# A change to a kernel

A Trainium2 kernel in raw Bass. Each change is traced through the code before it is run; then its result is given, and at the end why.

## The inputs

From the reference program:

~~~python
kernel_name = 'mk_xattn_ffn_d2_seqx_r8_8dd846'
~~~

The reference program's inputs, by name, type and shape:

~~~text
x: float32 [8, 128, 128]
ctx_1024: float32 [8, 77, 128]
L0_ffn_q_w: float32 [128, 128]
L0_ffn_q_b: float32 [128]
L0_ffn_k_w: float32 [128, 64]
L0_ffn_k_b: float32 [64]
L0_ffn_v_w: float32 [128, 64]
L0_ffn_v_b: float32 [64]
L0_ffn_o_w: float32 [128, 128]
L0_ffn_o_b: float32 [128]
L0_ffn_router_w: float32 [128, 8]
L0_ffn_router_b: float32 [8]
L0_ffn_w1: float32 [8, 128, 256]
L0_ffn_b1: float32 [8, 256]
L0_ffn_w2: float32 [8, 256, 128]
L0_ffn_b2: float32 [8, 128]
L1_xattn_w_sim: float32 [384]
L1_xattn_b_sim: float32 [1]
L1_xattn_W_qv: float32 [512, 128]
L1_xattn_b_qv: float32 [128]
L1_ffn_Wr: float32 [8, 128]
L1_ffn_W1: float32 [8, 128, 512]
L1_ffn_b1: float32 [8, 512]
L1_ffn_W2: float32 [8, 512, 128]
L1_ffn_b2: float32 [8, 128]
~~~

## The kernel

This version passes the check below. Parts that the changes do not touch are left out, as marked.

~~~python
import concourse.bass as bass
from concourse import mybir
from contextlib import ExitStack
FP32 = mybir.dt.float32
FP32R = mybir.dt.float32r
BF16 = mybir.dt.bfloat16
U32 = mybir.dt.uint32
ALU = mybir.AluOpType
ACT = mybir.ActivationFunctionType
AX = mybir.AxisListType
P = 128
D = 128
S = 128
BATCH = 8
CTX = 77
HALF = 4
NHALF = BATCH // HALF
UNITS = ((0, HALF), (HALF, HALF // 2), (HALF + HALF // 2, HALF // 2))
T = HALF * S
HEADS = 16
KPH = 4
LAT = HEADS * KPH
HD = D // HEADS
E0 = 8
# ... lines 25 to 32 left out
GROUPS = 4
LANES = 4
ROWS = 32
USED = TERMS * KPH
FRONT = ((0, 2), (2, 2), (4, 4))
BANK_A, BANK_B = (5, 2, 6), (7, 3, 4)
NFRONT = len(FRONT)
ROW_BANKS = (0, 1, 7, 5)
PARTS = 3
MUSED = PARTS * GROUPS
MROWS = P
def build(nc, x, ctx_in, q_w, q_b, k_w, k_b, v_w, v_b, o_w, o_b, router_w, router_b, w1, b1, w2, b2,
          w_sim, b_sim, w_qv, b_qv, wr, fw1, fb1, fw2, fb2, out):
    stack = ExitStack()
    with stack:
        def sb(name, shape, dt=FP32):
            return stack.enter_context(nc.sbuf_tensor(name, shape, dt))
# ... lines 50 to 54 left out
        xn = [sb(f"xn{i}", [P, BATCH, D]) for i in range(3)] + [x1]
        stats = sb("stats", [P, 4, BATCH, 6])
        mv = sb("mv", [P, 4, BATCH, 2])
        veps = sb("veps", [P, 4, BATCH])
        lnv = sb("lnv", [P, 4, BATCH])
        rstd = sb("rstd", [P, 4, BATCH])
# ... lines 61 to 67 left out
        sc = [sb("sc", [P, BATCH, CTX])] * 2
        pr = [sb("pr", [P, BATCH, CTX])] * 2
        mx = [sb(f"mx{i}", [P, BATCH]) for i in range(2)]
        rs = [sb(f"rs{i}", [P, BATCH]) for i in range(2)]
        rr = [sb(f"rr{i}", [P, BATCH]) for i in range(2)]
        pT = [sb("pT", [CTX, NHALF, T])] * 2
        wqk = sb("wqk", [D, 2 * LAT])
        qw_full = sb("qw_full", [D, D])
        wv = sb("wv", [D, LAT])
        vb = sb("vb", [P, LAT])
        qk = sb("qk", [P, NHALF, T])
        res1 = sb("res1", [P, NHALF, T])
        part = sb("part", [P, PARTS, BATCH * S], BF16)
        qbd = [sb(f"qbd{i}", [P, GROUPS, LANES, T], BF16) for i in range(NHALF)]
        kst = [sb(f"kst{i}", [P, GROUPS, T], BF16) for i in range(NHALF)]
        pexp = sb("pexp", [P, 3, LANES * S])
# ... lines 84 to 93 stand in the diff
        nmax = sb("nmax", [P, BATCH, GROUPS, LANES])
        nres1 = sb("nres1", [P, BATCH, GROUPS, LANES])
        DIAG = MROWS + MUSED
        spare = xn[2][:, :, :].rearrange("p b d -> p (b d)")
        msp = spare.bitcast(BF16)[:, 0:2 * LANES * DIAG].rearrange("p (a c) -> p a c", a=2)
        mT = sb("mT", [MROWS, 2, LANES, S], BF16)
        selg = sb("selg", [MROWS, GROUPS, S], BF16)
        selg_m = spare[:, LANES * DIAG:LANES * DIAG + MROWS].rearrange("p (g c) -> p g c", g=GROUPS)
        selg_c = sb("selg_c", [MROWS, GROUPS])
        rden = sb("rden", [P, 2, S])
        wo = sb("wo", [P, D])
        mla_hi = sb("mla_hi", [D, NHALF, T], FP32R)
        mla_lo = sb("mla_lo", [D, NHALF, T], FP32R)
        rw = sb("rw", [D, E0])
        rb = sb("rb", [P, E0])
        iota = sb("iota", [P, E0])
        lg = sb("lg", [P, BATCH, E0])
        ex = sb("ex", [P, BATCH, E0])
        pb = sb("pb", [P, BATCH, E0])
# ... lines 113 to 118 stand in the diff
        top = sb("top", [P, BATCH, 8])
        topi = sb("topi", [P, BATCH, 8], U32)
        topf = sb("topf", [P, BATCH, 2])
        eq = sb("eq", [P, 2, BATCH, E0])
        comb = sb("comb", [P, BATCH, E0])
        combT = sb("combT", [E0, NHALF, T])
# ... lines 125 to 132 left out
        flat = lambda v: v[:, :, :].rearrange("p h t -> p (h t)")
# ... lines 134 to 143 left out
        x2b = xn[0]
        wrn = sb("wrn", [E1, D])
        wrT = sb("wrT", [D, E1])
        f1s = sb("f1s", [D, F1 * P])
        f1_hi = sb("f1_hi", [D, F1 * P], FP32R)
        f1_lo = sb("f1_lo", [D, F1 * P], FP32R)
# ... lines 150 to 155 left out
        x3b = xn[2]
        ident = sb("ident", [P, P])
        identb = sb("identb", [P, P], BF16)
        selden = sb("selden", [P, P])
        ones = sb("ones", [P, P])
        NROW = E0 * F0 + F1 + 3 + 1 + 1
        R_FB1, R_SIM, R_OB, R_QK = E0 * F0, E0 * F0 + F1, E0 * F0 + F1 + 3, E0 * F0 + F1 + 4
        rows = sb("rows", [NROW, P])
        cols = sb("cols", [P, NROW])
# ... lines 165 to 176 stand in the diff
            h1_ps gelu_ok h2_ps moe_acc
            sr_ps sr_ok sim_ps sc1_ok sim_sub pr1_ok pn1_ok pT1_ps pT1_ok hq_ps hq_ok hh_ok
            mxT_ps nbm_ok eps_ok power_ok bex_ok batt_ok bT_ps bT_ok hb_ps hb_ok w14_ok x2b_ok qv_ps x3_ok
            x4hi_ok x4lo_ok l7_ps l7_sub ex7_ok p7_ok x3b_ok f1_ps g_ok f2_ps y_ok stored
            dve_step act_step pool_step""".split()
        s = {n: sem(n) for n in names}
        def counter(eng, steps):
            done = [0]
            def did(ins):
                ins.then_inc(steps, 1)
                done[0] += 1
                return done[0]
            def after(n):
                eng.wait_ge(steps, n)
# ... lines 191 to 193 left out
        def fseqs(u):
            return slice(FRONT[u][0], sum(FRONT[u]))
# ... lines 196 to 208 left out
        def sums(k):
            return sum(UNITS[j // E0][1] for j in range(k))
        def wide(t):
            return lambda n: t.unsqueeze(2).to_broadcast([t.shape[0], t.shape[1], n])
        def h1_bank(k, c):
            if k % 2 == 0 or k >= 2 * E0:
                return c
            return (6 if k < E0 else 4) + c
        block = stack.enter_context(nc.Block())
        def stages_of(text):
# ... lines 219 to 224 stand in the diff
            rows:0 rows:1 p1_qk:1 selg rows:2 rows:3
        """)
        LEAD = 6
        steps = BATCH * GROUPS
        meanwhile = {
            ('s1', (0, 1)): "p1_split:1 p1_scores:2",
            ('s1', (0, 3)): "p1_parts:1 p1_soft:2 p1_pT:2",
            ('s1', (1, 0)): "p1_v:1 p1_av:2",
            ('s2', (0, 0)): "p1_ln:2",
            ('s2', (0, 1)): "p1_norm1:2 p1_T2:2",
            ('s2', (0, 2)): "p1_qk:2 p1_split:2",
            ('s2', (0, 3)): "p1_parts:2 p1_v:2",
            ('s2', (4, 2)): "ctxw:0",
            ('av', (4, 1)): "ctxw:1",
            ('s2', (5, 1)): "oproj:0",
            ('av', (5, 2)): "router:0",
            ('av', (6, 1)): "combine:0",
            ('s2', (7, 0)): "p4_ctx:0",
            ('s2', (7, 2)): "p4_ctx:1",
            ('s2', (7, 3)): "cT:0",
# ... lines 245 to 290 left out
        def run(stages):
            for name, args in plan:
                if name in stages:
                    stages[name](*args)
        @block.sync
        def _(sp):
# ... lines 297 to 302 left out
            sp.dma_start(wqk[:, LAT:2 * LAT], k_w).then_inc(s["qkw_in"], 16)
            sp.dma_start(wv[:, :], v_w).then_inc(s["vw_in"], 16)
            sp.dma_start(vb[:, :], v_b.partition_broadcast(P)).then_inc(s["vw_in"], 16)
# ... lines 306 to 314 left out
            for dst, src in small:
                sp.dma_start(dst, src).then_inc(s["small_in"], 16)
            sp.dma_start(bsim[:, :], b_sim.partition_broadcast(P)).then_inc(s["sim_in"], 16)
            sp.dma_start(wrn[:, :], wr).then_inc(s["wr_in"], 16)
            sp.wait_ge(s["wo_zero"], 1)
            ow = o_w[0:LAT, :].rearrange("(g j v) d -> j g v d", g=GROUPS, j=LANES)
            for j in range(LANES):
                sp.dma_start(wo[ROWS * j:ROWS * j + LAT // LANES, :],
                             ow[j]).then_inc(s["ow_in"], 16)
            sp.dma_start(w1s[:, :, :], w1.rearrange("e p f -> p e f")).then_inc(s["w1_in"], 16)
            sp.dma_start(rw[:, :], router_w).then_inc(s["w1_in"], 16)
            sp.dma_start(rb[:, :], router_b.partition_broadcast(P)).then_inc(s["w1_in"], 16)
            sp.dma_start(w2s[:, :, :], w2.rearrange("e (c p) d -> p (e c) d", c=F0)).then_inc(s["w2_in"], 16)
            sp.dma_start(b2s[:, :], b2).then_inc(s["w2_in"], 16)
            def parts(u):
                h, c, n = u // 2, ftoks(u), FRONT[u][1] * S
                sp.wait_ge(s["part_ok"], u + 1)
                for q, r, m in Q_RUNS:
                    sp.dma_start(scratch_q[:, r:r + m, c],
                                 part[0:LAT, q:q + 1, c].to_broadcast([LAT, m, n])).then_inc(s[f"parts_out{u}"], 16)
                for q, r, m in K_RUNS:
# ... lines 336 to 345 stand in the diff
                    rows_ = slice(ROWS * j, ROWS * j + USED)
                    sq = scratch_q[:, :, c].rearrange("(g j k) r n -> j (k r) g n", g=GROUPS, j=LANES)[j]
                    sk = scratch_k[:, :, c].rearrange("(g j k) r n -> j (k r) g n", g=GROUPS, j=LANES)[j]
                    sp.dma_start(kst[h][rows_, :, d], sk).then_inc(s[f"stack_in{u}"], 16)
                    sp.dma_start(qbd[h][rows_, :, j, d], sq).then_inc(s[f"stack_in{u}"], 16)
                if u < NFRONT - 1:
                    return
                sp.dma_start(wqv[:, :, :], w_qv.rearrange("(k p) d -> p k d", k=4)).then_inc(s["qv_in"], 16)
                sp.dma_start(bqv[:, :], b_qv.partition_broadcast(P)).then_inc(s["qv_in"], 16)
                sp.dma_start(f1s[:, :], fw1[EID]).then_inc(s["f_in"], 16)
                sp.dma_start(f2s[:, :, :], fw2[EID].rearrange("(c p) d -> p c d", c=F1)).then_inc(s["f_in"], 16)
                sp.dma_start(fb2s[:, :], fb2[EID].partition_broadcast(P)).then_inc(s["f_in"], 16)
            def store(u):
                sp.wait_ge(s["y_ok"], through(u))
                sp.dma_start(out.rearrange("b t d -> t b d")[:, seqs(u), :], y[:, seqs(u), :]).then_inc(s["stored"], 16)
            run({"p1_parts": parts, "p5_end": store})
            sp.wait_ge(s["stored"], 16 * len(UNITS))
        @block.gpsimd
        def _(pool):
# ... lines 365 to 367 left out
            pool.affine_select(out=ident[:, :], in_=ident[:, :], compare_op=ALU.not_equal, fill=1.0, base=0,
                               pattern=[[-1, P]], channel_multiplier=1).then_inc(s["ident_ok"], 1)
            pool.memset(eps[:, :], LN_EPS).then_inc(s["eps_ok"], 1)
            pool.memset(wo[:, :], 0.0).then_inc(s["wo_zero"], 1)
            def clear(flat):
                n, step = flat.shape[1], 1024
                for i in range(0, n, step):
                    last = pool.memset(flat[:, i:min(n, i + step)], 0)
                return last
            def sel_rows(tile, parts_terms, first):
                a = did(pool.memset(tile.rearrange("p q g c -> p (q g c)").bitcast(U32), 0))
                after(a)
                for q, terms in enumerate(parts_terms):
                    heads = tile[:, q, :, :].rearrange("p g (j c) -> p (g j) c", j=LANES)
                    for r in terms:
                        v = heads[:, :, r:USED:TERMS]
# ... lines 384 to 393 stand in the diff
            def queries(h, a, n):
# ... lines 395 to 446 stand in the diff
                pool.tensor_tensor(out=x2b[:, seqs(u), :], in0=x2[:, seqs(u), :],
                                   in1=bqv[:, :].unsqueeze(1).to_broadcast([P, UNITS[u][1], D]), op=ALU.add).then_inc(s["x2b_ok"], 1)
            def rstd_of(i, u):
                pool.wait_ge(s[f"ln{i}_var"], u + 1)
# ... lines 451 to 457 stand in the diff
            act.preload_act_table_set("natural_log_exp_and_others")
            def rstd_of(i, u):
                act.wait_ge(s[f"ln{i}_var"], u + 1)
                act.wait_ge(s["eps_ok"], 1)
                a = did(act.activation(lnv[:, i, fseqs(u)], mv[:, i, fseqs(u), 1], ACT.Ln, bias=eps[:, 0:1]))
                after(a)
                act.activation(rstd[:, i, fseqs(u)], lnv[:, i, fseqs(u)], ACT.Exp, scale=-0.5).then_inc(s[f"ln{i}_rstd"], 1)
# ... lines 465 to 470 stand in the diff
                act.wait_ge(s["wr_ps"], 1)
                act.activation(wrT[:, :], ps[:, 0, 64:64 + E1], ACT.Copy).then_inc(s["wr_ok"], 1)
            def ctx_T(u):
                n = FRONT[u][1]
                act.wait_ge(s["ctxT_ps"], u + 1)
# ... lines 476 to 483 stand in the diff
            def qk_part0(u):
                act.wait_ge(s["qk_ps"], u + 1)
                act.wait_ge(s["cols_ok"], 1)
                act.activation(part[:, 0, ftoks(u)], ps[:, BANK_B[u], 0:FRONT[u][1] * S], ACT.Identity,
                               bias=cols[:, R_QK:R_QK + 1]).then_inc(s["part0_ok"], 1)
            def rows_of(g):
                act.wait_ge(s["rows_ps"], g + 1)
                act.activation(kst[0][:, g, :], ps[:, ROW_BANKS[g], :], ACT.Copy).then_inc(s["kq_ok"], 1)
            def maxT(b):
                act.wait_ge(s["mT_ps"], b + 1)
                if b >= 2:
                    act.wait_ge(s["s2_ps"], GROUPS * (b - 1))
                act.activation(mT[:, b % 2, :, :], ps[0:MROWS, 7, :].rearrange("p (j q) -> p j q", j=LANES), ACT.Copy).then_inc(s["mT_ok"], 1)
            def soft(b, g):
# ... lines 498 to 501 left out
                act.activation(pexp[:, n % 3, :], ps[:, 2 + n % 2, :], ACT.Exp, scale=KPH ** -0.5).then_inc(s["p_ok"], 1)
            def unnorm(b):
# ... lines 504 to 506 left out
                act.activation(un[:, b % 2, :], ps[:, 5 + b % 2, 0:S], ACT.Copy).then_inc(s["un_ok"], 1)
            def inverse(b):
# ... lines 509 to 513 left out
                act.activation(rden[:, b % 2, :], rden[:, b % 2, :], ACT.Exp, scale=-1.0).then_inc(s["rden_ok"], 1)
            def oproj(h):
# ... lines 516 to 519 left out
            def router(h):
# ... lines 521 to 525 left out
            def gelu0(u, e):
                k, n = u * E0 + e, UNITS[u][1] * S
                for c in range(F0):
# ... lines 529 to 531 left out
                    act.activation(hT[:, k % 2, c, 0:n], ps[:, h1_bank(k, c), 0:n], ACT.Gelu,
                                   bias=cols[:, e * F0 + c:e * F0 + c + 1]).then_inc(s["gelu_ok"], 1)
# ... lines 534 to 538 left out
            def x3_T(u):
                act.wait_ge(s["xT2_ps"], u + 1)
                act.activation(x3T[:, toks(u)], ps[:, bank_a[u], 0:UNITS[u][1] * S], ACT.Copy).then_inc(s["xT2_ok"], 1)
            def exps(u):
                act.wait_ge(s["sim_sub"], u + 1)
                act.activation(pr[1][:, seqs(u), :], sc[1][:, seqs(u), :], ACT.Exp).then_inc(s["pr1_ok"], 1)
                n = UNITS[u][1]
                act.wait_ge(s["nbm_ok"], u + 1)
                act.activation(bex[0:n, u, :], ps[0:n, bank_b[u], 0:S], ACT.Exp, bias=nbm[0:n, u:u + 1],
                               accum_out=bsum[0:n, u:u + 1]).then_inc(s["bex_ok"], 1)
            def pT_and_batt(u):
                n = UNITS[u][1]
                act.wait_ge(s["bT_ps"], u + 1)
                act.activation(battc[:, seqs(u)], ps[:, bank_b[u], 0:n], ACT.Copy).then_inc(s["bT_ok"], 1)
                act.wait_ge(s["pT1_ps"], u + 1)
                act.activation(prT[:, toks(u)], ps[0:CTX, bank_a[u], 0:n * S], ACT.Copy).then_inc(s["pT1_ok"], 1)
            def hq(u):
                n = UNITS[u][1]
                act.wait_ge(s["hb_ps"], u + 1)
                act.activation(hcbar[:, seqs(u)], ps[:, bank_b[u], 0:n], ACT.Copy).then_inc(s["hb_ok"], 1)
                act.wait_ge(s["hq_ps"], u + 1)
                act.activation(hqT[:, toks(u)], ps[:, bank_a[u], 0:n * S], ACT.Copy).then_inc(s["hq_ok"], 1)
            def x4_T(u):
                v = ps[:, bank_a[u], 0:UNITS[u][1] * S]
                act.wait_ge(s["xT3_ps"], u + 1)
                act.activation(x4T[:, toks(u)], v, ACT.Copy).then_inc(s["xT3_ok"], 1)
                act.activation(x4_hi[:, toks(u)], v, ACT.Copy).then_inc(s["x4hi_ok"], 1)
            def exp7(u):
                act.wait_ge(s["l7_sub"], u + 1)
                act.activation(ex7[:, seqs(u), :], lg7[:, seqs(u), :], ACT.Exp).then_inc(s["ex7_ok"], 1)
            def gelu1(u, c):
                k = F1 * u + c
# ... lines 571 to 577 stand in the diff
                 "p4_hq": hq, "p5_T": x4_T, "p5_f1": gelu1, "p5_exp": exp7})
        @block.vector
# ... lines 580 to 585 stand in the diff
                    a = did(dve.bn_stats(stats[:, i, b, :], src[:, b, :]))
                after(a)
                if i < 2:
                    for b in span:
                        last = dve.bn_aggr(mv[:, i, b, :], stats[:, i, b, :])
                    last.then_inc(s[f"ln{i}_var"], 1)
                    return
                for b in span:
                    a = did(dve.bn_aggr(mv[:, i, b, :], stats[:, i, b, :]))
                after(a)
                dve.tensor_scalar(veps[:, i, group], mv[:, i, group, 1], LN_EPS, None, ALU.add).then_inc(s[f"ln{i}_var"], 1)
# ... lines 597 to 604 stand in the diff
            def stats0(u):
                dve.wait_ge(s[f"x_in{u}"], 16)
                var_of(0, x0, fseqs(u))
            def ctx_w(h):
                dve.wait_ge(s["ctxT_ok"], NFRONT)
                dve.wait_ge(s["cols_ok"], 1)
                dve.tensor_scalar(ctxw[:, halves(h), :], ctxT[:, halves(h), :], cols[:, R_SIM + 2:R_SIM + 3],
                                  cols[:, R_SIM:R_SIM + 1], ALU.mult, ALU.add).then_inc(s["ctxw_ok"], 1)
                if h == 0:
                    dve.wait_ge(s["ones_ok"], 1)
                    dve.tensor_scalar(w2sq[:, :], ones[:, :], cols[:, R_SIM + 1:R_SIM + 2], None, ALU.mult).then_inc(s["w2sq_ok"], 1)
# ... lines 616 to 631 stand in the diff
                dve.wait_ge(s["av0_ps"], u + 1)
                dve.wait_ge(s["rr0_ok"], u + 1)
                for i in range(n):
                    b = a + i
                    dve.scalar_tensor_tensor(out=x1[:, b, :], in0=ps[:, BANK_B[u], i * D:(i + 1) * D], scalar=rr[0][:, b:b + 1],
                                             in1=x0[:, b, :], op0=ALU.mult, op1=ALU.add).then_inc(s["x1_ok"], 1)
            def ln1(u):
                dve.wait_ge(s["x1_ok"], sum(FRONT[u]))
                var_of(1, x1, fseqs(u))
# ... lines 641 to 650 stand in the diff
            def add_v(u):
                a, n = FRONT[u]
                h, i = a // HALF, a % HALF
# ... lines 654 to 666 stand in the diff
                dve.wait_ge(s["zero_q"], 1)
                for j in range(LANES):
                    r = slice(ROWS * j, ROWS * (j + 1))
                    last = dve.tensor_copy(qbd[0][r, g, j, 0:FRONT[0][1] * S], kst[0][r, g, T // 2:T])
                last.then_inc(s["qbd_ok"], 1)
            def s1(b, g):
                n = b * GROUPS + g
# ... lines 674 to 694 stand in the diff
                dve.tensor_tensor(out=aoT[:, h, i * S:(i + 1) * S], in0=un[:, b % 2, :], in1=rden[:, b % 2, :],
                                  op=ALU.mult).then_inc(s["ao_ok"], 1)
            def oproj(h):
                dve.wait_ge(s["mlahi_ok"], h + 1)
                dve.tensor_tensor(out=mla_lo[:, h, :], in0=mlaT[:, h, :], in1=mla_hi[:, h, :].bitcast(FP32),
                                  op=ALU.subtract).then_inc(s["mlalo_ok"], 1)
            def logits(hs, bank, h, bias, psum_ready, sub_done, neg, lg):
# ... lines 702 to 711 left out
                dve.tensor_tensor(out=lg[:, hs, :], in0=pb[:, hs, :], in1=wide(neg[:, hs])(E0), op=ALU.add).then_inc(sub_done, 1)
            def router(h):
                hs = halves(h)
                dve.wait_ge(s["w1_in"], 48)
                logits(hs, 4, h, rb, s["lg_ps"], s["lg_sub"], t1, lg)
            def combine(h):
# ... lines 718 to 751 left out
            def x2_start(h):
# ... lines 753 to 773 left out
            def sim(u):
                us, n = seqs(u), UNITS[u][1]
# ... lines 776 to 788 left out
            def probs1(u):
                us, n = seqs(u), UNITS[u][1]
# ... lines 791 to 810 left out
            def p4_out(u):
                dve.wait_ge(s["qv_ps"], u + 1)
                dve.wait_ge(s["x2b_ok"], u + 1)
                dve.tensor_tensor(out=x3[:, seqs(u), :], in0=ps[:, bank_b[u], 0:UNITS[u][1] * D].rearrange("p (b d) -> p b d", d=D),
                                  in1=x2b[:, seqs(u), :], op=ALU.add).then_inc(s["x3_ok"], 1)
# ... lines 816 to 818 left out
            def router1(u):
                dve.wait_ge(s["xT3_ok"], u + 1)
                dve.wait_ge(s["x4hi_ok"], u + 1)
                dve.tensor_tensor(out=x4_lo[:, toks(u)], in0=x4T[:, toks(u)], in1=x4_hi[:, toks(u)].bitcast(FP32),
                                  op=ALU.subtract).then_inc(s["x4lo_ok"], 1)
                logits(seqs(u), bank_b[u], u, None, s["l7_ps"], s["l7_sub"], n7, lg7)
            def prob7(u):
                us = seqs(u)
# ... lines 827 to 831 left out
                dve.tensor_tensor(out=p7[:, us], in0=ex7[:, us, EID], in1=n7[:, us], op=ALU.mult).then_inc(s["p7_ok"], 1)
                dve.wait_ge(s["p7_ok"], u + 1)
                dve.wait_ge(s["f_in"], 48)
                for b in range(us.start, us.stop):
                    last = dve.scalar_tensor_tensor(out=x3b[:, b, :], in0=fb2s[:, :], scalar=p7[:, b:b + 1],
                                                    in1=x3[:, b, :], op0=ALU.mult, op1=ALU.add)
                last.then_inc(s["x3b_ok"], 1)
            def last_add(u):
                a, n = UNITS[u]
                dve.wait_ge(s["x3b_ok"], u + 1)
                for i in range(n):
                    b = a + i
                    dve.wait_ge(s["f2_ps"], b + 1 if n <= 2 else a + n)
                    dve.scalar_tensor_tensor(out=y[:, b, :], in0=ps[:, (bank_a, bank_b)[i % 2][u], i // 2 * D:(i // 2 + 1) * D],
# ... lines 846 to 852 stand in the diff
        @block.tensor
        def _(pe):
            def mm(dst, lhsT, rhs, start=True, stop=True):
                return nc.tensor.matmul(dst, lhsT, rhs, start=start, stop=stop)
            def warm(n):
                pe.wait_ge(s["ones_ok"], 1)
# ... lines 859 to 861 left out
            def setup():
                pe.wait_ge(s["ident_ok"], 1)
                pe.wait_ge(s["small_in"], 96)
                nc.tensor.transpose(ps[:, 0, 0:NROW], rows[:, :], ident[0:NROW, 0:NROW]).then_inc(s["cols_ps"], 1)
                pe.wait_ge(s["wr_in"], 16)
                pe.wait_ge(s["cols_ok"], 1)
                nc.tensor.transpose(ps[:, 0, 64:64 + E1], wrn[:, :], ident[0:E1, 0:E1]).then_inc(s["wr_ps"], 1)
            def to_T(i, u):
                a, n = FRONT[u]
                for m in range(n):
                    pe.wait_ge(s[f"ln{i}_norm"], a + m + 1)
                    pe.wait_ge(s["ident_ok"], 1)
                    last = nc.tensor.transpose(ps[:, BANK_A[u], m * S:(m + 1) * S], xn[i][:, a + m, :], ident[:, :])
                last.then_inc(s[f"xT{i}_ps"], 1)
            def ctx_T(u):
                a, n = FRONT[u]
                pe.wait_ge(s[f"ctx_in{u}"], 16)
                pe.wait_ge(s["ident_ok"], 1)
                for m in range(n):
                    last = nc.tensor.transpose(ps[:, BANK_B[u], m * CTX:(m + 1) * CTX], ctxn[:, a + m, :], ident[0:CTX, 0:CTX])
                last.then_inc(s["ctxT_ps"], 1)
            def scores0(u):
                a, n = FRONT[u]
                pe.wait_ge(s["xT0_ok"], u + 1)
                pe.wait_ge(s["ctxT_ok"], u + 1)
                for m in range(n):
                    last = mm(ps[:, BANK_B[u], m * CTX:(m + 1) * CTX], flat(xT[0])[:, ftoks(u, m)], ctxT[:, a + m, :])
# ... lines 889 to 901 stand in the diff
                last.then_inc(s["av0_ps"], 1)
            def qkv(u):
                a, n = FRONT[u]
                pe.wait_ge(s["xT1_ok"], u + 1)
                pe.wait_ge(s["wqk_ok"], 1)
                pe.wait_ge(s["x1_ok"], a + n)
                mm(ps[:, BANK_B[u], 0:n * S], wqk[:, :], flat(xT[1])[:, ftoks(u)]).then_inc(s["qk_ps"], 1)
                pe.wait_ge(s["vw_in"], 32)
                for m in range(n):
                    last = mm(ps[:, BANK_A[u], m * LAT:(m + 1) * LAT], flat(xT[1])[:, ftoks(u, m)], wv[:, :])
# ... lines 912 to 914 left out
            def rows_of(g):
                pe.wait_ge(s["part_ok"], 1)
# ... lines 917 to 926 left out
            def s1(b, g):
                n, h, u = b * GROUPS + g, b // HALF, front_of(b)
                if u:
                    pe.wait_ge(s[f"stack_in{u}"], 16 * 2 * LANES)
# ... lines 931 to 945 left out
            def s2(b, g):
# ... lines 947 to 953 left out
                dst = ps[:, 2 + n % 2, :].rearrange("p (j q) -> p j q", j=LANES)
                mm(dst, kst[h][:, g, cols_of(b)], qbd[h][:, g, :, cols_of(b)], True, False)
                mm(dst, selg[:, g, :], mT[:, b % 2, :, :], False, True).then_inc(s["s2_ps"], 1)
            def av(b, g):
# ... lines 958 to 977 left out
            def oproj(h):
# ... lines 979 to 981 left out
            def router(h):
# ... lines 983 to 1079 left out
            def p4_out(u):
# ... lines 1081 to 1084 left out
                for m in range(n):
                    dst = ps[:, bank_b[u], m * D:(m + 1) * D]
# ... lines 1087 to 1138 left out
    for i, (shape, dtype) in enumerate(_OUTS):
# ... lines 1140 to 1145 left out
~~~

## The check

Each version is built for the chip and then run in the instruction-level simulator with its race detector on. The run must end, and the outputs must be finite and agree with the reference within bounds. A version can fail by a data race, a semaphore race, a deadlock, NaN or inf, wrong values, a read of memory that it has not written, or a refusal by the build. The simulator fills memory that was never written with NaN and refuses most reads of bytes that still belong to an earlier tile. The race detector takes semaphore waits and drains, with what follows from them, as order. Queue order serves between TensorE's matmuls and transposes, except in the row-tile case below; on another engine it does not order a compute instruction's write after an earlier compute instruction's read, whatever the distance. It also counts as data races, when nothing orders them, two engines on one PSUM bank and 32-partition quadrant, reads included; two matmuls from different row tiles of one tiling mode into one bank and quadrant; and two Pool instructions in which different Q7 cores both read or both write the same 16 partitions, the cores being counted from each operand's start partition. A wait on an engine's compute instruction covers its earlier compute instructions. Most reads of SBUF or PSUM bytes last written under another tensor's name are refused, padding included.

## Change 1, to the kernel above

~~~diff
--- before.py
+++ after.py
@@ -84,10 +84,14 @@
         un = sb("un", [P, 2, S])
         aoT = sb("aoT", [P, NHALF, T])
         mlaT = sb("mlaT", [D, NHALF, T])
-        vpad = [sb(f"vpad{i}", [P, HALF, GROUPS, LANES, ROWS]) for i in range(NHALF)]
+        VB = GROUPS * LANES * ROWS
+        vflat = [sb(f"vpad{i}", [P, HALF * VB + GROUPS * KPH]) for i in range(NHALF)]
+        vpad = [v[:, 0:HALF * VB].rearrange("p (b g j c) -> p b g j c", g=GROUPS, j=LANES, c=ROWS) for v in vflat]
+        vdiag = [[v[:, b * VB:(b + 1) * VB + GROUPS * KPH].rearrange("p (g x) -> p g x", g=GROUPS)[:, :, 0:LANES * ROWS].rearrange(
+            "p g (j c) -> p g j c", j=LANES)[:, :, :, 0:KPH] for b in range(HALF)] for v in vflat]
         selq, selk = (v[:, :, :].rearrange("p h t -> p (h t)").bitcast(BF16)[:, 0:PARTS * GROUPS * P].rearrange("p (q g c) -> p q g c", q=PARTS, g=GROUPS)
                       for v in (mlaT, aoT))
-        dead = [v[:, :, :, :, :].rearrange("p b g j c -> p (b g j c)") for v in vpad]
+        dead = [v[:, 0:HALF * VB] for v in vflat]
         hT = dead[0].rearrange("p (a c t) -> p a c t", a=2, c=F0)
         gT = qbd[0][:, :, :, :].rearrange("p g j t -> p (g j t)").bitcast(FP32).rearrange("p (c t) -> p c t", c=F1)
         x2, x3 = (dead[1][:, n * BATCH * D:(n + 1) * BATCH * D].rearrange("p (b d) -> p b d", d=D) for n in range(2))
@@ -113,6 +117,7 @@
         lg7 = sb("lg7", [P, BATCH, E1])
         power = sb("power", [P, BATCH])
         eps = sb("eps", [P, 1])
+        nil = sb("nil", [P, 1])
         t1 = sb("t1", [P, BATCH])
         t2 = sb("t2", [P, BATCH])
         t3 = sb("t3", [P, BATCH])
@@ -165,12 +170,12 @@
         ps = stack.enter_context(nc.psum_tensor("ps", [P, 8, 512], FP32))
         scratch_q = nc.dram_tensor("scratch_q", (LAT, TERMS, BATCH * S), BF16, kind="Internal").ap()
         scratch_k = nc.dram_tensor("scratch_k", (LAT, TERMS, BATCH * S), BF16, kind="Internal").ap()
-        names = """x_in0 x_in1 x_in2 ctx_in0 ctx_in1 ctx_in2 small_in sim_in wr_in qkw_in vw_in ow_in w1_in w2_in qv_in f_in
-            ident_ok identb_ok selden_ok zero_q zero_k ones_v wo_zero ones_ok iota_ok wqk_ok
+        names = """nil_ok x_in0 x_in1 x_in2 ctx_in0 ctx_in1 ctx_in2 small_in sim_in wr_in qkw_in vw_in ow_in w1_in w2_in qv_in f_in
+            ident_ok identb_ok selden_ok zero_q zero_q1 zero_k zero_v1 ones_v wo_zero ones_ok iota_ok wqk_ok
             cols_ps cols_ok wr_ps wr_ok ctxw_ok w2sq_ok w1_split f1_split
             ln0_var ln1_var ln2_var ln3_var ln0_rstd ln1_rstd ln2_rstd ln3_rstd
             ln0_norm ln1_norm ln2_norm ln3_norm xT0_ps xT1_ps xT2_ps xT3_ps xT0_ok xT1_ok xT2_ok xT3_ok
-            ctxT_ps ctxT_ok sc0_ps sc0_sub pr0_ok rr0_ok pT0_ps pT0_ok av0_ps x1_ok
+            ctxT_ps ctxT_ok sc0_ps sc0_max pr0_ok rr0_ok pT0_ps pT0_ok av0_ps x1_ok
             qk_ps part0_ok res_ok v_ps v_ok part_ok parts_out1 parts_out2 stack_in1 stack_in2 selqk_ok rows_ps kq_ok qbd_ok
             s1_ps s1_max msp_zero msp_ok selm_ok selc_ok selg_ok mT_ps mT_ok s2_ps p_ok av_ps un_ok den_ps ln_ok rden_ok ao_ok
             o_ps mla_ok mlahi_ok mlalo_ok lg_ps lg_sub ex_ok comb_ok cT_ps cT_ok b2_ps x2_init
@@ -219,6 +224,8 @@
             found = [w.partition(":") for w in text.split()]
             return [(name, tuple(int(a) for a in args.split(",")) if args else ()) for name, _, args in found]
         plan = stages_of("""
+            z_sel:0 z_sel:1 z_wqk z_q:0 z_identb z_mask z_msp z_v:0 z_selg z_den z_q:1 z_v:1 z_v:2 a_q:0 a_q:1 a_q:2 a_q:3 a_v:0 a_v:1 a_k z_const
+            w1:0 w1:1 w1:2 w1:3 w1:4 w1:5 w1:6 w1:7 fw1
             warm:20 p1_stats:0 p1_ctx:0 p1_stats:1 p1_norm:0 p1_T:0 warm:4 p1_ctx:1 p1_norm:1 p1_scores:0 p1_T:1 warm:2
             p1_soft:0 p1_pT:0 p1_scores:1 p1_stats:2 p1_av:0 p1_soft:1 p1_ln:0 p1_pT:1 p1_norm:2 p1_norm1:0 setup
             p1_av:1 p1_T2:0 p1_ctx:2 p1_ln:1 p1_qk:0 p1_split:0 p1_T:2 p1_norm1:1 p1_T2:1 p1_v:0
@@ -336,10 +343,11 @@
                     sp.dma_start(scratch_k[:, r:r + m, c],
                                  part[LAT:2 * LAT, q:q + m, c]).then_inc(s[f"parts_out{u}"], 16)
                 sp.wait_ge(s[f"parts_out{u}"], 16 * (len(Q_RUNS) + len(K_RUNS)))
-                sp.wait_ge(s["zero_q"], u + 1)
                 if h:
+                    sp.wait_ge(s["zero_q1"], GROUPS)
                     sp.wait_ge(s["zero_k"], 1)
                 else:
+                    sp.wait_ge(s["zero_q"], u + 1)
                     sp.wait_ge(s["qbd_ok"], GROUPS)
                 d = slice(c.start - h * T, c.stop - h * T)
                 for j in range(LANES):
@@ -384,10 +392,14 @@
                         last = pool.affine_select(out=v, in_=v, compare_op=ALU.not_equal, fill=1.0, base=-first,
                                                   pattern=[[-KPH, HEADS], [-1, KPH]], channel_multiplier=1)
                 last.then_inc(s["selqk_ok"], 1)
-            def values(h, i, n):
-                v = vpad[h][:, i:i + n]
-                a = did(clear(v.rearrange("p b g j c -> p (b g j c)").bitcast(U32)))
-                after(a)
+            def values(u):
+                i, n = FRONT[u][0] % HALF, FRONT[u][1]
+                v = vpad[u // 2][:, i:i + n]
+                if u < NFRONT - 1:
+                    a = did(clear(v.rearrange("p b g j c -> p (b g j c)").bitcast(U32)))
+                    after(a)
+                else:
+                    pool.wait_ge(s["zero_v1"], 2)
                 for g in range(GROUPS):
                     last = pool.memset(v[:, :, g, :, 16 + KPH * g:16 + KPH * (g + 1)], 1.0)
                 last.then_inc(s["ones_v"], 1)
@@ -395,52 +407,72 @@
                 for g in range(GROUPS):
                     last = pool.memset(qbd[h][:, g, :, a * S:(a + n) * S].bitcast(U32), 0)
                 last.then_inc(s["zero_q"], 1)
-            sel_rows(selk, [(0, 3, 5), (1, 4), (2,)], LAT)
-            sel_rows(selq, [(0, 1, 2), (3, 4), (5,)], 0)
-            pool.wait_ge(s["qkw_in"], 32)
-            pool.tensor_copy(wqk[:, 0:LAT].rearrange("p (h k) -> p h k", k=KPH),
-                             qw_full[:, :].rearrange("p (h d) -> p h d", d=HD)[:, :, 0:KPH]).then_inc(s["wqk_ok"], 1)
-            queries(0, 0, 2)
-            a = did(pool.memset(identb[:, :], 0.0))
-            after(a)
-            pool.affine_select(out=identb[:, :], in_=identb[:, :], compare_op=ALU.not_equal, fill=1.0, base=0,
-                               pattern=[[-1, P]], channel_multiplier=1).then_inc(s["identb_ok"], 1)
-            a = did(pool.memset(selg_m[:, :, :], 0.0))
-            after(a)
-            pool.affine_select(out=selg_m[:, :, :], in_=selg_m[:, :, :], compare_op=ALU.not_equal, fill=1.0, base=0,
-                               pattern=[[-1, GROUPS], [-GROUPS, MROWS // GROUPS]], channel_multiplier=1).then_inc(s["selm_ok"], 1)
-            pool.memset(msp[:, :, :], 0.0).then_inc(s["msp_zero"], 1)
-            values(0, 0, 2)
-            pool.wait_ge(s["selc_ok"], 1)
-            pool.tensor_copy(selg[:, :, :], selg_c[:, :].unsqueeze(2).to_broadcast([MROWS, GROUPS, S])).then_inc(s["selg_ok"], 1)
-            a = did(pool.memset(selden[:, :], 0.0))
-            after(a)
-            v = selden[:, :].rearrange("p (j x) -> p j x", j=LANES)
-            for lo, base in ((0, -16), (16, -16)):
-                last = pool.affine_select(out=v[:, :, lo:lo + 16], in_=v[:, :, lo:lo + 16], compare_op=ALU.not_equal,
-                                          fill=1.0, base=base, pattern=[[-ROWS, LANES], [-1, 16]], channel_multiplier=1)
-            last.then_inc(s["selden_ok"], 1)
-            queries(0, 2, 2)
-            values(0, 2, 2)
-            queries(1, 0, 4)
-            clear(kst[1][:, :, :].rearrange("p g t -> p (g t)").bitcast(U32)).then_inc(s["zero_k"], 1)
-            values(1, 0, 4)
-            pool.memset(power[:, :], -0.5).then_inc(s["power_ok"], 1)
-            for e in range(E0):
-                last = pool.memset(iota[:, e:e + 1], float(e))
-            last.then_inc(s["iota_ok"], 1)
-            pool.wait_ge(s["part_ok"], NFRONT)
-            pool.wait_ge(s["w1_in"], 48)
-            for e in range(E0):
+            def select(i):
+                if i == 0:
+                    sel_rows(selk, [(0, 3, 5), (1, 4), (2,)], LAT)
+                else:
+                    sel_rows(selq, [(0, 1, 2), (3, 4), (5,)], 0)
+            def pick_q():
+                pool.wait_ge(s["qkw_in"], 32)
+                pool.tensor_copy(wqk[:, 0:LAT].rearrange("p (h k) -> p h k", k=KPH),
+                                 qw_full[:, :].rearrange("p (h d) -> p h d", d=HD)[:, :, 0:KPH]).then_inc(s["wqk_ok"], 1)
+            def ident_b():
+                a = did(pool.memset(identb[:, :], 0.0))
+                after(a)
+                pool.affine_select(out=identb[:, :], in_=identb[:, :], compare_op=ALU.not_equal, fill=1.0, base=0,
+                                   pattern=[[-1, P]], channel_multiplier=1).then_inc(s["identb_ok"], 1)
+            def group_mask():
+                a = did(pool.memset(selg_m[:, :, :], 0.0))
+                after(a)
+                pool.affine_select(out=selg_m[:, :, :], in_=selg_m[:, :, :], compare_op=ALU.not_equal, fill=1.0, base=0,
+                                   pattern=[[-1, GROUPS], [-GROUPS, MROWS // GROUPS]], channel_multiplier=1).then_inc(s["selm_ok"], 1)
+            def maxima():
+                pool.memset(msp[:, :, :], 0.0).then_inc(s["msp_zero"], 1)
+            def group_rows():
+                pool.wait_ge(s["selc_ok"], 1)
+                pool.tensor_copy(selg[:, :, :], selg_c[:, :].unsqueeze(2).to_broadcast([MROWS, GROUPS, S])).then_inc(s["selg_ok"], 1)
+            def denominators():
+                a = did(pool.memset(selden[:, :], 0.0))
+                after(a)
+                v = selden[:, :].rearrange("p (j x) -> p j x", j=LANES)
+                for lo, base in ((0, -16), (16, -16)):
+                    last = pool.affine_select(out=v[:, :, lo:lo + 16], in_=v[:, :, lo:lo + 16], compare_op=ALU.not_equal,
+                                              fill=1.0, base=base, pattern=[[-ROWS, LANES], [-1, 16]], channel_multiplier=1)
+                last.then_inc(s["selden_ok"], 1)
+            def constants():
+                pool.memset(power[:, :], -0.5).then_inc(s["power_ok"], 1)
+                for e in range(E0):
+                    last = pool.memset(iota[:, e:e + 1], float(e))
+                last.then_inc(s["iota_ok"], 1)
+            def split_w1(e):
+                if e == 0:
+                    pool.wait_ge(s["part_ok"], NFRONT)
+                    pool.wait_ge(s["w1_in"], 48)
                 a = did(pool.tensor_copy(w1_hi[:, e, :], w1s[:, e, :]))
                 after(a)
                 pool.tensor_tensor(out=w1_lo[:, e, :], in0=w1s[:, e, :], in1=w1_hi[:, e, :].bitcast(FP32),
                                    op=ALU.subtract).then_inc(s["w1_split"], 1)
-            pool.wait_ge(s["f_in"], 48)
-            a = did(pool.tensor_copy(f1_hi[:, :], f1s[:, :]))
-            after(a)
-            pool.tensor_tensor(out=f1_lo[:, :], in0=f1s[:, :], in1=f1_hi[:, :].bitcast(FP32),
-                               op=ALU.subtract).then_inc(s["f1_split"], 1)
+            def split_f1():
+                pool.wait_ge(s["f_in"], 48)
+                a = did(pool.tensor_copy(f1_hi[:, :], f1s[:, :]))
+                after(a)
+                pool.tensor_tensor(out=f1_lo[:, :], in0=f1s[:, :], in1=f1_hi[:, :].bitcast(FP32),
+                                   op=ALU.subtract).then_inc(s["f1_split"], 1)
+            def split_max(b):
+                pool.wait_ge(s["s1_max"], GROUPS * (b + 1))
+                pool.wait_ge(s["msp_zero"], 1)
+                if b >= 2:
+                    pool.wait_ge(s["mT_ps"], b - 1)
+                v = nmax[:, b].rearrange("p g j -> p j g")
+                r1 = nres1[:, b].rearrange("p g j -> p j g")
+                m = msp[:, b % 2, :].rearrange("p (j c) -> p j c", j=LANES)[:, :, 0:MUSED].rearrange("p j (q g) -> p j q g", g=GROUPS)
+                a = did(pool.tensor_copy(m[:, :, 0, :], v))
+                after(a)
+                a = did(pool.tensor_tensor(out=r1, in0=v, in1=m[:, :, 0, :], op=ALU.subtract))
+                after(a)
+                a = did(pool.tensor_copy(m[:, :, 1, :], r1))
+                after(a)
+                pool.tensor_tensor(out=m[:, :, 2, :], in0=r1, in1=m[:, :, 1, :], op=ALU.subtract).then_inc(s["msp_ok"], 1)
             def x2_bias(u):
                 pool.wait_ge(s["moe_acc"], sums(E0 * (u + 1)))
                 pool.wait_ge(s["qv_in"], 32)
@@ -451,7 +483,10 @@
                 pool.wait_ge(s["power_ok"], 1)
                 pool.tensor_tensor(out=rstd[:, i, seqs(u)], in0=veps[:, i, seqs(u)], in1=power[:, seqs(u)],
                                    op=ALU.pow).then_inc(s[f"ln{i}_rstd"], 1)
-            run({"p4_ln": lambda u: rstd_of(2, u), "x2b": x2_bias, "p5_ln": lambda u: rstd_of(3, u)})
+            run({"z_sel": select, "z_wqk": pick_q, "z_q": lambda u: queries(0, FRONT[u][0], FRONT[u][1]), "z_identb": ident_b,
+                 "z_mask": group_mask, "z_msp": maxima, "z_v": values,
+                 "z_selg": group_rows, "z_den": denominators, "z_const": constants, "msp": split_max, "w1": split_w1, "fw1": split_f1,
+                 "p4_ln": lambda u: rstd_of(2, u), "x2b": x2_bias, "p5_ln": lambda u: rstd_of(3, u)})
         @block.scalar
         def _(act):
             did, after = counter(act, s["act_step"])
@@ -465,6 +500,16 @@
             def xT_of(i, u):
                 act.wait_ge(s[f"xT{i}_ps"], u + 1)
                 act.activation(flat(xT[i])[:, ftoks(u)], ps[:, BANK_A[u], 0:FRONT[u][1] * S], ACT.Copy).then_inc(s[f"xT{i}_ok"], 1)
+            def zero(flat):
+                act.wait_ge(s["nil_ok"], 1)
+                return act.activation(flat, nil[:, :].to_broadcast([P, flat.shape[1]]), ACT.Copy)
+            def queries(g):
+                zero(qbd[1][:, g].rearrange("p j t -> p (j t)").bitcast(FP32)).then_inc(s["zero_q1"], 1)
+            def values(i):
+                v = vpad[1][:, :, :, :, :].rearrange("p b g j c -> p (b g j c)")
+                zero(v[:, i * 1024:(i + 1) * 1024]).then_inc(s["zero_v1"], 1)
+            def keys():
+                zero(kst[1][:, :, :].rearrange("p g t -> p (g t)").bitcast(FP32)).then_inc(s["zero_k"], 1)
             def setup():
                 act.wait_ge(s["cols_ps"], 1)
                 act.activation(cols[:, :], ps[:, 0, 0:NROW], ACT.Copy).then_inc(s["cols_ok"], 1)
@@ -476,8 +521,12 @@
                 act.activation(ctxT[:, fseqs(u), :], ps[:, BANK_B[u], 0:n * CTX].rearrange("p (b c) -> p b c", c=CTX),
                                ACT.Copy).then_inc(s["ctxT_ok"], 1)
             def soft0(u):
-                act.wait_ge(s["sc0_sub"], u + 1)
-                act.activation(pr[0][:, fseqs(u), :], sc[0][:, fseqs(u), :], ACT.Exp).then_inc(s["pr0_ok"], 1)
+                a, n = FRONT[u]
+                act.wait_ge(s["sc0_max"], u + 1)
+                for m in range(n):
+                    b = a + m
+                    act.activation(pr[0][:, b, :], ps[:, BANK_B[u], m * CTX:(m + 1) * CTX], ACT.Exp, bias=mx[0][:, b:b + 1],
+                                   accum_out=rs[0][:, b:b + 1]).then_inc(s["pr0_ok"], 1)
             def pT0(u):
                 act.wait_ge(s["pT0_ps"], u + 1)
                 act.activation(flat(pT[0])[:, ftoks(u)], ps[0:CTX, BANK_A[u], 0:FRONT[u][1] * S], ACT.Copy).then_inc(s["pT0_ok"], 1)
@@ -571,7 +620,7 @@
                 act.wait_ge(s["f1_ps"], k + 1)
                 act.activation(gT[:, c, toks(u)], ps[:, (bank_a, bank_b)[c % 2][u], 0:UNITS[u][1] * S], ACT.Gelu,
                                bias=cols[:, R_FB1 + c:R_FB1 + c + 1]).then_inc(s["g_ok"], 1)
-            run({"setup": setup, "p1_stats": lambda u: rstd_of(0, u), "p1_ctx": ctx_T, "p1_T": lambda u: xT_of(0, u),
+            run({"a_q": queries, "a_v": values, "a_k": keys, "setup": setup, "p1_stats": lambda u: rstd_of(0, u), "p1_ctx": ctx_T, "p1_T": lambda u: xT_of(0, u),
                  "p1_soft": soft0, "p1_pT": pT0, "p1_ln": lambda u: rstd_of(1, u), "p1_T2": lambda u: xT_of(1, u),
                  "p1_qk": qk_part0, "p4_ctx": sim0, "mT": maxT, "s2": soft, "un": unnorm, "den": inverse, "oproj": oproj, "router": router,
                  "cT": comb_T, "gelu": gelu0, "rows": rows_of, "p4_T": x3_T, "p4_exp": exps, "p4_pT": pT_and_batt,
@@ -580,6 +629,7 @@
         def _(dve):
             did, after = counter(dve, s["dve_step"])
             dve.memset(ones[:, :], 1.0).then_inc(s["ones_ok"], 1)
+            dve.memset(nil[:, :], 0.0).then_inc(s["nil_ok"], 1)
             def var_of(i, src, group):
                 span = range(group.start, group.stop)
                 for b in span:
@@ -597,8 +647,9 @@
             def norm_of(i, src, group, u):
                 dve.wait_ge(s[f"ln{i}_rstd"], u + 1)
                 for b in range(group.start, group.stop):
-                    dve.tensor_scalar(xn[i][:, b, :], src[:, b, :], mv[:, i, b, 0:1], rstd[:, i, b:b + 1],
-                                      ALU.subtract, ALU.mult).then_inc(s[f"ln{i}_norm"], 1)
+                    dve.scalar_tensor_tensor(out=xn[i][:, b, :], in0=src[:, b, :], scalar=mv[:, i, b, 0:1],
+                                             in1=rstd[:, i, b:b + 1].to_broadcast([P, D]), op0=ALU.subtract,
+                                             op1=ALU.mult).then_inc(s[f"ln{i}_norm"], 1)
             def sel_groups():
                 dve.wait_ge(s["selm_ok"], 1)
                 dve.tensor_reduce(selg_c[:, :], selg_m[:, :, :], axis=AX.X, op=ALU.add).then_inc(s["selc_ok"], 1)
@@ -616,16 +667,11 @@
             def scores0(u):
                 us, n = fseqs(u), FRONT[u][1]
                 dve.wait_ge(s["sc0_ps"], u + 1)
-                v = ps[:, BANK_B[u], 0:n * CTX].rearrange("p (b c) -> p b c", c=CTX)
-                a = did(dve.tensor_reduce(mx[0][:, us], v, axis=AX.X, op=ALU.max))
-                after(a)
-                dve.tensor_tensor(out=sc[0][:, us, :], in0=v, in1=wide(mx[0][:, us])(CTX),
-                                  op=ALU.subtract).then_inc(s["sc0_sub"], 1)
+                dve.tensor_reduce(mx[0][:, us], ps[:, BANK_B[u], 0:n * CTX].rearrange("p (b c) -> p b c", c=CTX), axis=AX.X,
+                                  op=ALU.max, negate=True).then_inc(s["sc0_max"], 1)
             def soft0(u):
                 us = fseqs(u)
-                dve.wait_ge(s["pr0_ok"], u + 1)
-                a = did(dve.tensor_reduce(rs[0][:, us], pr[0][:, us, :], axis=AX.X, op=ALU.add))
-                after(a)
+                dve.wait_ge(s["pr0_ok"], sum(FRONT[u]))
                 dve.reciprocal(rr[0][:, us], rs[0][:, us]).then_inc(s["rr0_ok"], 1)
             def av0(u):
                 a, n = FRONT[u]
@@ -641,10 +687,9 @@
             def split(u):
                 c = ftoks(u)
                 dve.wait_ge(s["part0_ok"], u + 1)
-                a = did(dve.scalar_tensor_tensor(out=flat(res1)[:, c], in0=ps[:, BANK_B[u], 0:FRONT[u][1] * S], scalar=cols[:, R_QK:R_QK + 1],
-                                                 in1=part[:, 0, c], op0=ALU.add, op1=ALU.subtract))
-                after(a)
-                a = did(dve.tensor_copy(part[:, 1, c], flat(res1)[:, c]))
+                for dst in (flat(res1)[:, c], part[:, 1, c]):
+                    a = did(dve.scalar_tensor_tensor(out=dst, in0=ps[:, BANK_B[u], 0:FRONT[u][1] * S], scalar=cols[:, R_QK:R_QK + 1],
+                                                     in1=part[:, 0, c], op0=ALU.add, op1=ALU.subtract))
                 after(a)
                 dve.tensor_tensor(out=part[:, 2, c], in0=flat(res1)[:, c], in1=part[:, 1, c],
                                   op=ALU.subtract).then_inc(s["part_ok"], 1)
@@ -654,13 +699,10 @@
                 dve.wait_ge(s["v_ps"], u + 1)
                 dve.wait_ge(s["ones_v"], u + 1)
                 dve.wait_ge(s["vw_in"], 32)
-                w = GROUPS * KPH
-                for g in range(GROUPS):
+                for m in range(n):
                     last = dve.tensor_tensor(
-                        out=vpad[h][:, i:i + n, g, :, KPH * g:KPH * (g + 1)],
-                        in0=ps[:, BANK_A[u], 0:n * LAT].rearrange("p (b n) -> p b n", n=LAT)[:, :, w * g:w * (g + 1)].rearrange("p b (j v) -> p b j v", v=KPH),
-                        in1=vb[:, w * g:w * (g + 1)].rearrange("p (j v) -> p j v", v=KPH).unsqueeze(1).to_broadcast([P, n, LANES, KPH]),
-                        op=ALU.add)
+                        out=vdiag[h][i + m], in0=ps[:, BANK_A[u], m * LAT:(m + 1) * LAT].rearrange("p (g j v) -> p g j v", g=GROUPS, v=KPH),
+                        in1=vb[:, :].rearrange("p (g j v) -> p g j v", g=GROUPS, v=KPH), op=ALU.add)
                 last.then_inc(s["v_ok"], 1)
             def rows_of(g):
                 dve.wait_ge(s["kq_ok"], g + 1)
@@ -674,21 +716,6 @@
                 dve.wait_ge(s["s1_ps"], n + 1)
                 dve.tensor_reduce(nmax[:, b, g, :], ps[:, n % 2, :].rearrange("p (j t) -> p j t", t=S), axis=AX.X,
                                   op=ALU.max, negate=True).then_inc(s["s1_max"], 1)
-            def maxima(b):
-                dve.wait_ge(s["s1_max"], GROUPS * (b + 1))
-                dve.wait_ge(s["msp_zero"], 1)
-                if b >= 2:
-                    dve.wait_ge(s["mT_ps"], b - 1)
-                v = nmax[:, b].rearrange("p g j -> p j g")
-                r1 = nres1[:, b].rearrange("p g j -> p j g")
-                m = msp[:, b % 2, :].rearrange("p (j c) -> p j c", j=LANES)[:, :, 0:MUSED].rearrange("p j (q g) -> p j q g", g=GROUPS)
-                a = did(dve.tensor_copy(m[:, :, 0, :], v))
-                after(a)
-                a = did(dve.tensor_tensor(out=r1, in0=v, in1=m[:, :, 0, :], op=ALU.subtract))
-                after(a)
-                a = did(dve.tensor_copy(m[:, :, 1, :], r1))
-                after(a)
-                dve.tensor_tensor(out=m[:, :, 2, :], in0=r1, in1=m[:, :, 1, :], op=ALU.subtract).then_inc(s["msp_ok"], 1)
             def norm(b):
                 h, i = b // HALF, b % HALF
                 dve.wait_ge(s["rden_ok"], b + 1)
@@ -846,7 +873,7 @@
                                              scalar=p7[:, b:b + 1], in1=x3b[:, b, :], op0=ALU.mult, op1=ALU.add).then_inc(s["y_ok"], 1)
             run({"p1_stats": stats0, "ctxw": ctx_w, "p1_scores": scores0, "p1_soft": soft0, "p1_av": av0, "p1_ln": ln1,
                  "p1_norm": lambda u: norm_of(0, x0, fseqs(u), u), "p1_norm1": lambda u: norm_of(1, x1, fseqs(u), u),
-                 "p1_split": split, "p1_v": add_v, "selg": sel_groups, "s1": s1, "msp": maxima, "norm": norm, "oproj": oproj, "router": router, "combine": combine, "x2_init": x2_start, "rows": rows_of,
+                 "p1_split": split, "p1_v": add_v, "selg": sel_groups, "s1": s1, "norm": norm, "oproj": oproj, "router": router, "combine": combine, "x2_init": x2_start, "rows": rows_of,
                  "acc": acc, "p4_ln": ln2, "p4_norm": lambda u: norm_of(2, x2, seqs(u), u), "p4_simd": sim, "p4_nbm": nbmax,
                  "p4_probs": probs1, "p4_hh": products, "p4_outd": p4_out, "p5_ln": ln3,
                  "p5_norm": lambda u: norm_of(3, x3, seqs(u), u), "p5_router": router1, "p5_prob": prob7, "p5_end": last_add})
@@ -889,13 +916,13 @@
                 last.then_inc(s["sc0_ps"], 1)
             def pT0(u):
                 a, n = FRONT[u]
-                pe.wait_ge(s["pr0_ok"], u + 1)
-                for m in range(n):
+                for m in range(n):
+                    pe.wait_ge(s["pr0_ok"], a + m + 1)
                     last = nc.tensor.transpose(ps[0:CTX, BANK_A[u], m * S:(m + 1) * S], pr[0][:, a + m, :], ident[:, :])
                 last.then_inc(s["pT0_ps"], 1)
             def av0(u):
                 a, n = FRONT[u]
-                pe.wait_ge(s["sc0_sub"], u + 1)
+                pe.wait_ge(s["pr0_ok"], a + n)
                 pe.wait_ge(s["pT0_ok"], u + 1)
                 for m in range(n):
                     last = mm(ps[:, BANK_B[u], m * D:(m + 1) * D], flat(pT[0])[:, ftoks(u, m)], ctxn[:, a + m, :])
~~~

### Trace

1. Hunks in order:
 - `vflat`/`vpad`/`vdiag`/`dead`: value buffers become 2064 words wide, with a diagonal view.
 - `nil` [P,1] added.
 - Names: `nil_ok`, `zero_q1`, `zero_v1` added; `sc0_sub` becomes `sc0_max`.
 - Plan: Pool stages `z_*`, ACT stages `a_*`, then `w1:0`..`w1:7 fw1`, all ahead of `warm:20`.
 - SP `parts`: half 1 waits on `zero_q1` and `zero_k`.
 - Pool `values(u)`: last unit waits on `zero_v1`.
 - Pool prologue becomes stage functions; `split_max` is new.
 - Pool run table extended with these.
 - ACT `zero`, `queries`, `values`, `keys`.
 - ACT `soft0`: exp straight from PSUM with bias and accumulator.
 - ACT run table; DVE memset of `nil`.
 - DVE `norm_of`: now `scalar_tensor_tensor`.
 - DVE `scores0`/`soft0`: negated max, reciprocal only.
 - DVE `split`: two results from PSUM.
 - DVE `add_v`: one add per sequence through `vdiag`.
 - DVE `maxima` and its run entry removed.
 - PE `pT0`/`av0`: per-sequence `pr0_ok` waits.

2. Does `vdiag` address the same words as the old output? VB = 4*4*32 = 512. For sequence b the slice has 528 words, split as 4 rows of 132; the first 128 of each split as 4 by 32, of which 0:4 is kept. Element (g,j,k) is at b*512 + 132g + 32j + k = b*512 + 128g + 32j + (4g+k), which is `vpad[b,g,j,4g+k]`. For b = 3 the end is 2064, the buffer's width. The ones sit at 16+4g, so they are disjoint. The right operands split 64 as (g j v), matching the old `w*g` slices with w = 16. Three free dimensions, as before. Closed.

3. Zeroing by ACT. `zero` waits for `nil_ok`, incremented by DVE's second instruction. `qbd[1][:, g]` is 4*512 BF16 = 1024 FP32 words; `kst[1]` is 2048 BF16 = 1024 words; `vpad[1]` is 2048 words in two pieces. `a_q` gives `zero_q1` = 4 and SP waits for GROUPS = 4; `a_k` gives `zero_k` = 1; `a_v` gives `zero_v1` = 2, awaited by Pool before its ones. A zero-step input from SBUF is a read broadcast. The DMA and Pool writes follow the zeros by those waits. Closed.

4. The remaining `zero_q` count. `z_q:0` and `z_q:1` give 2. `parts(1)` has h = 0 and waits for 2; `rows_of` waits for 1. `parts(2)` no longer needs it. `ones_v` reaches 1, 2, 3 from `z_v:0`..`z_v:2`, matching `u + 1`. Closed.

5. Softmax of the first attention. DVE reduces BANK_B[u] with `negate=True`, then `sc0_max`. ACT waits for it, so the two reads of the bank do not overlap. Each exp increments `pr0_ok`: totals 2, 4, 8. DVE waits for `sum(FRONT[u])` = 0+2, 2+2, 4+4, and PE `pT0` for a+m+1. PE overwrites BANK_B[u] in `av0` only after `pr0_ok` reaches a+n, when all ACT reads have finished. `mx` now holds minus the maximum, which is what the bias needs, and `rs` is the accumulator sum. Closed.

6. `split`: for u = 0 the two instructions write `res1` and `part[:,1]`, each computing PSUM + bias - part0. `after(a)` waits on the second, which covers the first. The second rounds to BF16 on output, as the former copy did. `norm_of` computes (src - mean)*rstd through a broadcast `in1`, legal in SBUF. Closed.

7. `split_max` on Pool: operands `nmax`, `nres1`, `msp` are all SBUF, so the rule in the Trainium skill's PSUM page that GpSimd cannot touch PSUM is met. `after(a)` orders each step on Pool, and `mT_ps >= b - 1` guards reuse of the `b % 2` slot. The operation is sound in itself. What remains is when Pool reaches it.

8. Pool's stage order. `run` does `for name, args in plan:` and issues stages in plan order. Before, Pool's W1 split waited inline, and the maxima were on DVE, so the maxima did not depend on Pool's progress past that wait. Now Pool meets `w1:0` in the second line of the plan, before every `msp`, and there executes `pool.wait_ge(s["part_ok"], NFRONT)`, that is `part_ok >= 3`.

9. Who supplies the third increment? `part_ok` is incremented only at the end of DVE `split(u)`. `p1_split:0` is in the opening text; `p1_split:1` goes with `('s1', (0, 1))`; `p1_split:2` goes with `('s2', (0, 2))`. `split(2)` waits for `part0_ok >= 3`, which ACT's `qk_part0(2)` gives after `qk_ps >= 3` from PE's `qkv(2)`. That `p1_qk:2` is also tied to `('s2', (0, 2))`, so PE and ACT come to it after their parts of `s2` for (0,0) and (0,1), whether the extra work stands just before or just after its key.

10. What does `s2(0,0)` need? Its second matmul reads `mT[:, 0, :, :]`, written by ACT's `maxT(0)`, which waits for `mT_ps >= 1`. ACT also has `maxT(0)` before `soft(0,0)`, which is before `qk_part0(2)`. `mT_ps` comes from PE's transpose of the maxima in `msp` (that body is left out, but `msp_ok` is the semaphore of those data). The maxima in `msp` for b = 0 are written now only by Pool's `split_max(0)`, since DVE's `maxima` and its `"msp": maxima` entry are gone.

11. Closing the loop with values: Pool stands at `part_ok >= 3` with `part_ok` at 2; the third needs `split(2)`; that needs `qkv(2)` on PE and `qk_part0(2)` on ACT; these stand behind `s2(0,0)` and `maxT(0)`; these need `split_max(0)`, issued by Pool after `w1:0`. Could the omitted plan lines break it? They are untouched by the diff, and the names `w1` and `fw1` first appear in this change, at the front of the plan, so nothing printed moves them later. Placing `msp:0` ahead of `w1:0` is not possible from the shown text, as the front text precedes the attention stages.

12. The next wait has the same fault: `fw1` waits for `f_in >= 48`, and SP issues those loads at the end of `parts(2)`, which itself first waits for `part_ok >= 3`. So even past `w1`, Pool is held behind the same late event.

13. Earlier Pool waits for a prior stop: `z_selg` waits for `selc_ok`, given by DVE's `selg` stage. DVE first runs `p1_v:0`, needing `ones_v >= 1` from `z_v:0`, which precedes `z_selg`. `z_wqk` needs only loads. `z_v:2` needs ACT's opening zeros. So Pool does arrive at `w1:0`. The opening stages showed no race in steps 2 to 6.

14. Weighing: the front-end edits hold in addresses, counts and bank order. The cycle Pool → `split(2)` → `s2(0,0)` → `split_max(0)` → Pool rests on waits and queue order rather than timing, so it holds on every schedule. The expected failure is a hang with Pool waiting on `part_ok` and PE waiting on the maxima; the one reservation is the left-out plan lines.

Verdict before the run: it deadlocks (chance of passing: 4 in 100).

### Result

The version deadlocked.

~~~text
DeadlockException: Deadlock detected!
simulate(): machine quiescent with 8 timeline(s) still parked — deadlock:
  Core 0: DVE waits for PE, PE waits for PL, PL waits for DVE.
  Core 0: DVE is stuck at I-1015 (TensorReduce, kernel.py:717): s1_ps (Sem181) is 4 and must be >= 5. PE I-1833 (Matmult, kernel.py:883) would add 1, but comes 9 instructions after I-1822, where PE is stuck; 27 more instructions would add to it.
  Core 0: PE is stuck at I-1822 (EventSemaphore, just before kernel.py:883): msp_ok (Sem184) is 0 and must be >= 1. PL I-272 (TensorTensor, kernel.py:475) would add 1, but comes 23 instructions after I-235, where PL is stuck; 7 more instructions would add to it.
  Core 0: PL is stuck at I-235 (EventSemaphore, just before kernel.py:451): part_ok (Sem172) is 2 and must be >= 3. DVE I-1054 (TensorTensor, kernel.py:694) would add 1, but comes 27 instructions after I-1015, where DVE is stuck.
  Core 0: SP is stuck at I-99 (DMACopy, kernel.py:340): part_ok (Sem172) is 2 and must be >= 3. DVE I-1054 (TensorTensor, kernel.py:694) would add 1, but comes 27 instructions after I-1015, where DVE is stuck.
  Core 0: ACT is stuck at I-463 (Activation, kernel.py:545): mT_ps (Sem188) is 0 and must be >= 1. PE I-1826 (Matmult, kernel.py:883) would add 1, but comes 4 instructions after I-1822, where PE is stuck; 7 more instructions would add to it.
~~~

## Trying a fix

Steps 8 to 12 found this: PL at I-235 needs part_ok 3 and has 2, PE at I-1822 lacks msp_ok, DVE at I-1015 lacks s1_ps 5. Pool's `w1` stages must follow `p1_split:2`, and `fw1` must follow `p1_parts:2`; existing `meanwhile` texts provide both places.

~~~diff
--- before.py
+++ after.py
@@ -226,5 +226,4 @@
         plan = stages_of("""
             z_sel:0 z_sel:1 z_wqk z_q:0 z_identb z_mask z_msp z_v:0 z_selg z_den z_q:1 z_v:1 z_v:2 a_q:0 a_q:1 a_q:2 a_q:3 a_v:0 a_v:1 a_k z_const
-            w1:0 w1:1 w1:2 w1:3 w1:4 w1:5 w1:6 w1:7 fw1
             warm:20 p1_stats:0 p1_ctx:0 p1_stats:1 p1_norm:0 p1_T:0 warm:4 p1_ctx:1 p1_norm:1 p1_scores:0 p1_T:1 warm:2
             p1_soft:0 p1_pT:0 p1_scores:1 p1_stats:2 p1_av:0 p1_soft:1 p1_ln:0 p1_pT:1 p1_norm:2 p1_norm1:0 setup
@@ -241,6 +240,6 @@
             ('s2', (0, 1)): "p1_norm1:2 p1_T2:2",
             ('s2', (0, 2)): "p1_qk:2 p1_split:2",
-            ('s2', (0, 3)): "p1_parts:2 p1_v:2",
-            ('s2', (4, 2)): "ctxw:0",
+            ('s2', (0, 3)): "p1_parts:2 p1_v:2 w1:0 w1:1 w1:2 w1:3 w1:4 w1:5 w1:6 w1:7",
+            ('s2', (4, 2)): "ctxw:0 fw1",
             ('av', (4, 1)): "ctxw:1",
             ('s2', (5, 1)): "oproj:0",
~~~

With `w1` after `p1_split:2` and `fw1` after `p1_parts:2`, each Pool wait in these moved stages looks back in the plan, so the maxima of sequence 0 are issued first. Counts of `w1_split` and `f1_split` stay the same. The risk is a left-out consumer placed earlier than expected, or a race in the later phases, which the stopped run never reached; the `msp` bytes lie in `xn[2]`, whose later writers follow Pool's `ln2_rstd`. Chance of passing: 85 in 100.

The patched version passed the check.

The run confirms that with `w1` behind `p1_split:2` and `fw1` behind `p1_parts:2` the program ends with right values and no race; the patched version was not run on a chip. The patch cures the cycle and adds no wait. The wait on `part_ok` never let the splits run before the attention loop, so the patch gives up nothing there; the maxima that Pool issues after them queue behind all eight splits. The "must follow" of the try is stricter than the rule, which asks only that Pool issue `w1:0` after every Pool stage that `split(2)` depends on, and `fw1` after every one that the loads in `parts(2)` depend on. The plan lines that place the `msp` stages are left out; that `msp:0` comes before the new place of `w1:0` rests on the pass. Later `meanwhile` texts could hold `w1` too, if its left-out readers come later still.

## Why change 1 failed

The rule is that a wait in an engine's in-order stream must not depend on a stage queued behind it in that stream. The order comes from `run`, which issues every engine's stages in plan order. Before the change DVE ran `maxima`, so `split(2)` depended on nothing that Pool issued after its inline wait; the change put the maxima, on which it depends through the queues of DVE and PE, behind that wait. A chip would hang too, since these are real waits that nothing can satisfy; the Trainium skill's page on debugging hangs lists unsatisfiable semaphore waits as a cause.

The trace in hindsight. Steps 8 to 11 decided it, and they hold. The trace followed the loop through `qkv(2)` and `qk_part0(2)`; the message closes it one place earlier, with DVE held at an `s1` reduce, a wait that the trace did not list. Step 10 rested on the left-out body of the maxima transpose, and step 11 on left-out plan lines; the result bears both out. Step 12's second wait, `f_in` >= 48, was never reached in the failing run; the patched version keys `fw1` to `('s2', (4, 2))`, behind the loads that SP issues in `parts(2)`. The patched version's pass shows no fault in the front-end edits or in the maxima on Pool.

To carry over. When work moves to another engine's in-order queue, list every wait that engine meets before the moved stage, and check that none needs, directly or through the queues of other engines, the moved stage or any other stage queued behind that wait.
